# A change to a kernel

A Trainium2 kernel in Tile for eight cores. Each change is traced through the code before it is run; then its result is given, and at the end why.

## The inputs

From the reference program:

~~~python
kernel_name = 'mk_seq_preln_d2_jaxref_r8_4c7b14'
~~~

The reference program's inputs, by name, type and shape, before any split over the cores:

~~~text
L0_attn_z: bfloat16 [4, 1024, 128]
L0_attn_W_qkv: bfloat16 [384, 128]
L0_ffn_w_gate: bfloat16 [352, 128]
L0_ffn_w_up: bfloat16 [352, 128]
L0_ffn_w_down: bfloat16 [128, 352]
L1_attn_w_qkv: bfloat16 [384, 128]
L1_attn_w_out: bfloat16 [128, 128]
L1_attn_b_out: bfloat16 [128]
L1_ffn_router_w: bfloat16 [128, 8]
L1_ffn_w1: bfloat16 [8, 128, 512]
L1_ffn_w2: bfloat16 [8, 512, 128]
L1_ffn_bias: bfloat16 [1, 1, 128]
~~~

## The kernel

This version passes the check below.

~~~python
import ml_dtypes
import numpy as np
import concourse.bass as bass
import concourse.tile as tile
from concourse import mybir
F32 = mybir.dt.float32
BF = mybir.dt.bfloat16
I32 = mybir.dt.int32
U32 = mybir.dt.uint32
AF = mybir.ActivationFunctionType
OP = mybir.AluOpType
AX = mybir.AxisListType
NPBF = ml_dtypes.bfloat16
SCALE = float(1.0 / np.sqrt(np.float32(8.0)))
EPS = 1e-5
SAFE = 75.0
GROUPS = [list(range(8))]
def input_shard_spec():
    return {"L0_attn_z": (("core_a", "core_b"), None, None)}
def _consts():
    ident = np.eye(128, dtype=np.float32)
    padp = np.zeros((128, 4, 144), np.float32)
    for j in range(4):
        for g in range(4):
            for d in range(8):
                padp[32 * j + d, g, 32 * j + 8 * g + d] = 1.0
            padp[32 * j + 8, g, 128 + 4 * j + g] = 1.0
    e8 = np.zeros((128, 32), np.float32)
    e8[:, 8] = 1.0
    blk = np.zeros((128, 16), np.float32)
    for r in range(128):
        blk[r, r // 8] = 1.0
    gmask = np.zeros((128, 8), np.float32)
    jmask = np.zeros((128, 2), np.float32)
    for r in range(128):
        gmask[r, (r // 8) % 8] = 1.0
        jmask[r, (r // 32) % 2] = 1.0
    ones = np.zeros((128, 1), np.float32)
    ones[8::32] = 1.0
    io8 = np.tile(np.arange(8, dtype=np.float32)[None], (128, 1))
    big = np.concatenate([padp.reshape(128, 576), e8, blk], axis=1).astype(NPBF)
    small = np.concatenate([np.ones((128, 1)), gmask, jmask, ones, io8], axis=1).astype(np.float32)
    return ident.astype(NPBF), big, small
def _rot_tables():
    i = np.arange(4, dtype=np.float32)
    theta = (np.float32(10000.0) ** (np.float32(-2.0) * (i - np.float32(1.0)) / np.float32(8))).astype(np.float32)
    m = np.arange(1024, dtype=np.float32)
    ang = (m[:, None] * theta).astype(np.float32)
    c = np.cos(ang).astype(np.float32)
    s = np.sin(ang).astype(np.float32)
    rows = (np.arange(128) % 8) // 2
    cf = c[:, rows].T
    sf = s[:, rows].T
    out = np.zeros((2, 128, 2, 2, 512), np.float32)
    for par in range(2):
        for r in range(2):
            pr = par if r == 0 else 1 - par
            out[par, :, r, 0] = cf[:, pr::2]
            out[par, :, r, 1] = sf[:, pr::2]
    return out.astype(NPBF)
def _masks():
    k = np.arange(128)[:, None]
    q = np.arange(128)[None]
    big = np.float32(3.3e38)
    out = np.zeros((2, 128, 2, 128), np.float32)
    for par in range(2):
        out[par, :, 0] = np.where(k <= q, big, 0)
        out[par, :, 1] = np.where(k < q, big, 0) if par == 0 else np.where(k <= q, big, 0)
    return out.astype(NPBF)
def _rank_mats():
    k = np.arange(128)[:, None]
    q = np.arange(128)[None]
    strict = (k < q).astype(np.float32)
    incl = (k <= q).astype(np.float32)
    one = np.ones((128, 128), np.float32)
    out = np.zeros((8, 128, 3, 8, 128), np.float32)
    for c in range(8):
        for r in range(8):
            if r // 2 < c // 2:
                out[c, :, 0, r] = one
            if r // 2 == c // 2:
                out[c, :, 1, r] = one
                if r == c:
                    out[c, :, 2, r] = strict
                else:
                    out[c, :, 2, r] = strict if c % 2 == 0 else incl
    return out.astype(NPBF)
def kernel(tc: tile.TileContext, ins: dict, outs: list) -> None:
    nc = tc.nc
    PE, DVE, ACT, POOL, SP = nc.tensor, nc.vector, nc.scalar, nc.gpsimd, nc.sync
    out = outs[0]
    ident_np, big_np, small_np = _consts()
    ident_d = nc.inline_tensor(ident_np, name="c_ident")
    big_d = nc.inline_tensor(big_np, name="c_big")
    small_d = nc.inline_tensor(small_np, name="c_small")
    rot_d = nc.inline_tensor(_rot_tables(), name="c_rot")
    msk_d = nc.inline_tensor(_masks(), name="c_msk")
    rank_d = nc.inline_tensor(_rank_mats(), name="c_rank")
    from contextlib import ExitStack
    with ExitStack() as es:
        cp = es.enter_context(tc.tile_pool(name="cp", bufs=1))
        wk = es.enter_context(tc.tile_pool(name="wk", bufs=2))
        ep = es.enter_context(tc.tile_pool(name="ep", bufs=6))
        pp = es.enter_context(tc.tile_pool(name="pp", bufs=1, space=bass.MemoryType.PSUM))
        def ps_sc(name):
            return pp.tile([128, 2, 512], F32, tag="sc", bufs=3, name=name)
        def ps_av(name):
            return pp.tile([128, 512], F32, tag="av", bufs=1, name=name)
        def ps_ms(name):
            return pp.tile([128, 512], F32, tag="ms", bufs=1, name=name)
        ACT.preload_act_table_set("exp_and_others")
        z = ins["L0_attn_z"]
        x_all = cp.tile([128, 2, 4, 128], BF, name="x_all")
        zv = z[0].rearrange("(n p r) d -> r p n d", p=128, r=2)
        ident = cp.tile([128, 128], BF, name="ident")
        big = cp.tile([128, big_np.shape[1]], BF, name="big")
        small = cp.tile([128, small_np.shape[1]], F32, name="small")
        w0 = cp.tile([128, 3, 128], BF, name="w0")
        for h in range(2):
            for r in range(2):
                SP.dma_start(out=x_all[:, r, 2 * h : 2 * h + 2], in_=zv[r][:, 2 * h : 2 * h + 2])
        ACT.dma_start(out=ident[:], in_=ident_d[:, :])
        ACT.dma_start(out=w0[:], in_=ins["L0_attn_W_qkv"].rearrange("(c p) d -> p c d", p=128))
        SP.dma_start(out=small[:], in_=small_d[:, :])
        ACT.dma_start(out=big[:], in_=big_d[:, :])
        ident = ident[:]
        padp = big[:, 0:576].rearrange("p (g c) -> p g c", g=4)
        e8 = big[:, 576:608]
        blk16 = big[:, 608:624]
        allone = small[:, 0:1]
        gmask = small[:, 1:9]
        jmask = small[:, 9:11]
        onescol = small[:, 11:12]
        io8 = small[:, 12:20]
        pid_pe = PE.partition_id()
        par_pe = pid_pe % 2
        partner = (pid_pe + 1 - par_pe * 2).with_bounds(min_val=0, max_val=7)
        pid_sp = SP.partition_id()
        par_sp = pid_sp % 2
        wq_p = cp.tile([128, 4, 128], BF, name="wq_p")
        wk_p = cp.tile([128, 4, 128], BF, name="wk_p")
        mhalf = cp.tile([128, 4], F32, name="mhalf")
        e_t = cp.tile([128, 16], F32, name="e_t")
        vp0 = cp.tile([128, 2, 4, 16, 32], BF, name="vp0")
        negm = cp.tile([128, 4, 512], BF, name="negm")
        def ln_stats(blocks):
            nb = len(blocks)
            st = wk.tile([128, nb, 6], F32, tag=f"st{nb}", name="st")
            mv = wk.tile([128, nb, 2], F32, tag=f"mv{nb}", name="mv")
            rs = wk.tile([128, 2, nb], F32, tag=f"rs{nb}", name="rs")
            for i, b in enumerate(blocks):
                DVE.bn_stats(out=st[:, i, :], in_=b)
            for i in range(nb):
                DVE.bn_aggr(out=mv[:, i, :], in_=st[:, i, :])
            POOL.tensor_scalar(out=rs[:, 0, :], in0=mv[:, :, 1], scalar1=EPS, scalar2=None, op0=OP.add)
            POOL.tensor_tensor(out=rs[:, 1, :], in0=rs[:, 0, :], in1=mhalf[:, 0:nb], op=OP.pow)
            return mv, rs
        def ln_apply(o, x, mv, rs, i):
            DVE.tensor_scalar(
                out=o, in0=x, scalar1=mv[:, i, 0:1], scalar2=rs[:, 1, i : i + 1], op0=OP.subtract, op1=OP.mult
            )
        def fp4(x, o, cols, tag):
            nbk = cols // 16
            am = wk.tile([128, 2, nbk], F32, tag=tag + "am", name="am")
            s, inv = am[:, 0, :], am[:, 1, :]
            xb = x.rearrange("p (b k) -> p b k", k=16)
            DVE.tensor_reduce(out=s, in_=xb, axis=AX.X, op=OP.max, apply_absolute_value=True)
            DVE.tensor_scalar(out=s, in0=s, scalar1=1.0 / 6.0, scalar2=1e-12, op0=OP.mult, op1=OP.max)
            DVE.reciprocal(out=inv, in_=s)
            DVE.tensor_scalar(out=inv, in0=inv, scalar1=1.0 - 2.0**-22, scalar2=None, op0=OP.mult)
            v = wk.tile([128, cols], F32, tag=tag + "v", name="fv")
            m = wk.tile([128, cols], F32, tag=tag + "m", name="fm")
            vb = v[:].rearrange("p (b k) -> p b k", k=16)
            DVE.tensor_tensor(out=vb, in0=xb, in1=inv.unsqueeze(2).to_broadcast([128, nbk, 16]), op=OP.mult)
            DVE.tensor_scalar(
                out=m[:].bitcast(I32), in0=v[:].bitcast(I32), scalar1=0x7F800000, scalar2=None, op0=OP.bitwise_and
            )
            DVE.tensor_scalar(out=m[:], in0=m[:], scalar1=1.0, scalar2=1.5 * 2.0**22, op0=OP.max, op1=OP.mult)
            DVE.tensor_tensor(out=v[:], in0=v[:], in1=m[:], op=OP.add)
            DVE.tensor_tensor(out=v[:], in0=v[:], in1=m[:], op=OP.subtract)
            DVE.tensor_tensor(
                out=o.rearrange("p (b k) -> p b k", k=16),
                in0=vb,
                in1=s.unsqueeze(2).to_broadcast([128, nbk, 16]),
                op=OP.mult,
            )
        z0 = cp.tile([128, 2, 4, 128], BF, name="z0")
        zT = cp.tile([128, 2, 512], BF, name="zT")
        k0 = [cp.tile([128, 2, 512], BF, tag=f"k_{g}", name=f"k0_{g}") for g in range(4)]
        q0 = [cp.tile([128, 2, 512], BF, tag=f"q_{g}", name=f"q0_{g}") for g in range(4)]
        wq_c = cp.tile([128, 128], BF, name="wq_c")
        wk_c = cp.tile([128, 128], BF, name="wk_c")
        wv_c = cp.tile([128, 128], BF, name="wv_c")
        def fill_w0():
            w0t = ps_ms("w0t")
            for c in range(3):
                PE.matmul(w0t[:, c * 128 : (c + 1) * 128], lhsT=w0[:, c, :], rhs=ident, start=True, stop=True)
            wc_v = w0t[:, 0:384].rearrange("p (h w d) -> p w h d", w=3, d=8)
            wp_v = w0t[:, 0:384].rearrange("p (j g w d) -> p w g j d", j=4, g=4, w=3)
            h8 = lambda t: t[:].rearrange("p (h d) -> p h d", d=8)
            p8 = lambda t: t[:].rearrange("p g (j r) -> p g j r", j=4)[:, :, :, 0:8]
            for g in range(4):
                ACT.copy(out=p8(wk_p)[:, g], in_=wp_v[:, 1, g])
                ACT.copy(out=p8(wq_p)[:, g], in_=wp_v[:, 0, g])
            ACT.copy(out=h8(wv_c), in_=wc_v[:, 2])
            ACT.copy(out=h8(wq_c), in_=wc_v[:, 0])
            ACT.copy(out=h8(wk_c), in_=wc_v[:, 1])
        def q_proj(g, lo, hi, shift):
            qp = ps_ms("qp")
            PE.matmul(
                qp[:, lo:hi], lhsT=wq_p[:, g, :], rhs=zT[:, bass.ds(par_pe, 1), lo:hi], start=True, stop=not shift
            )
            if shift:
                PE.matmul(qp[:, lo:hi], lhsT=ident, rhs=negm[:, g, lo:hi], start=False, stop=True)
            for jp in range(2):
                DVE.tensor_scalar(
                    out=q0[g][:, jp, lo:hi], in0=qp[:, lo:hi], scalar1=jmask[:, jp : jp + 1], scalar2=None, op0=OP.mult
                )
        def k_proj(g, h, eng):
            lo, hi = h * 256, (h + 1) * 256
            kp = ps_ms("kp")
            for r in range(2):
                PE.matmul(
                    kp[:, r * 256 : (r + 1) * 256], lhsT=wk_p[:, g, :], rhs=zT[:, r, lo:hi], start=True, stop=True
                )
            kv = kp[:].rearrange("p (r c) -> p r c", r=2)
            if eng is ACT:
                ACT.activation(out=k0[g][:, :, lo:hi], in_=kv, func=AF.Identity, bias=onescol)
            else:
                DVE.tensor_scalar(out=k0[g][:, :, lo:hi], in0=kv, scalar1=onescol, scalar2=None, op0=OP.add)
        def v_proj(h):
            vps = ps_ms("vps")
            for r in range(2):
                for n in range(2):
                    c = r * 256 + n * 128
                    PE.matmul(
                        vps[:, c : c + 128],
                        lhsT=zT[:, r, (2 * h + n) * 128 : (2 * h + n + 1) * 128],
                        rhs=wv_c[:],
                        start=True,
                        stop=True,
                    )
            for r in range(2):
                DVE.tensor_copy(
                    out=vp0[:, r, 2 * h : 2 * h + 2, :, 0:8],
                    in_=vps[:, r * 256 : (r + 1) * 256].rearrange("p (n h d) -> p n h d", n=2, d=8),
                )
        bnd = cp.tile([16, 8], F32, name="bnd")
        flagi = cp.tile([1, 1], I32, name="flagi")
        def score_norms():
            for i in range(3):
                b = ps_ms("bk")
                if i < 2:
                    PE.matmul(b[:], lhsT=wk_c[:], rhs=zT[:, i, :], start=True, stop=True)
                else:
                    PE.matmul(b[:], lhsT=wq_c[:], rhs=zT[:, bass.ds(par_pe, 1), :], start=True, stop=True)
                sq = wk.tile([128, 512], BF, tag="sq", name="sq")
                DVE.tensor_copy(out=sq[:], in_=b[:])
                POOL.tensor_tensor(out=sq[:], in0=sq[:], in1=sq[:], op=OP.mult)
                nk = ps_ms("nk")
                PE.matmul(nk[0:16, :], lhsT=blk16, rhs=sq[:], start=True, stop=True)
                DVE.tensor_reduce(out=bnd[:, i : i + 1], in_=nk[0:16, :], axis=AX.X, op=OP.max)
        def score_flag():
            DVE.tensor_tensor(out=bnd[:, 3:4], in0=bnd[:, 0:1], in1=bnd[:, 1:2], op=OP.max)
            DVE.tensor_tensor(out=bnd[:, 4:5], in0=bnd[:, 3:4], in1=bnd[:, 2:3], op=OP.mult)
            DVE.tensor_scalar(
                out=bnd[:, 5:6], in0=bnd[:, 4:5], scalar1=(SAFE / SCALE) ** 2, scalar2=None, op0=OP.is_gt
            )
            bs = ps_ms("bs")
            PE.matmul(bs[0:1, 0:1], lhsT=bnd[:, 5:6], rhs=allone[0:16, :], start=True, stop=True)
            return DVE.tensor_copy(out=flagi[:], in_=bs[0:1, 0:1])
        def find_max():
            for g in range(4):
                if g > 1:
                    k_proj(g, 0, DVE)
                    k_proj(g, 1, DVE)
                q_proj(g, 0, 512, False)
                mx = wk.tile([128, 4, 128], BF, tag="mx_f", bufs=1, name="mx_f")
                DVE.memset(mx[:], 0.0)
                for n in range(4):
                    for j in range(4):
                        fs = ps_sc("fs")
                        for r in range(2):
                            PE.matmul(
                                fs[:, r, :],
                                lhsT=q0[g][32 * j : 32 * j + 32, j % 2, n * 128 : (n + 1) * 128],
                                rhs=k0[g][32 * j : 32 * j + 32, r, :],
                                start=True,
                                stop=True,
                                tile_position=(32 * j, 0),
                            )
                        DVE.tensor_reduce(
                            out=mx[:, n, 32 * j + 8 : 32 * j + 9], in_=fs[:], axis=AX.XY, op=OP.max, negate=True
                        )
                    ft = ps_ms("ft")
                    PE.matmul(ft[:, 0:128], lhsT=mx[:, n, :], rhs=ident, start=True, stop=True)
                    DVE.tensor_copy(out=negm[:, g, n * 128 : (n + 1) * 128], in_=ft[:, 0:128])
        pend = []
        def flush():
            while pend:
                pend.pop(0)()
        def pair(av, g, kt, qf, vt, n, qlo, qn, first, last, mask, after=None, into=None):
            es = []
            for jp in range(2):
                ps = ps_sc("s")
                psv = ps[:].rearrange("p a (r c) -> p a r c", r=2)
                for r in range(2):
                    for t in range(2):
                        PE.matmul(
                            psv[:, t, r, 0:qn],
                            lhsT=kt[64 * t : 64 * t + 64, r, n * 128 : (n + 1) * 128],
                            rhs=qf(jp)[64 * t : 64 * t + 64, qlo : qlo + qn],
                            start=True,
                            stop=True,
                            tile_position=(64 * t, 0),
                        )
                e = into[jp] if into else ep.tile([128, 2, 2, 256], BF, tag="e", name="e")
                ACT.activation(out=e[:, :, :, 0:qn], in_=psv[:, :, :, 0:qn], func=AF.Exp, scale=SCALE)
                if mask:
                    DVE.tensor_tensor(
                        out=e[:, :, :, 0:128],
                        in0=e[:, :, :, 0:128],
                        in1=msk[:].unsqueeze(1).to_broadcast([128, 2, 2, 128]),
                        op=OP.min,
                    )
                es.append(e)
            flush()
            def weigh():
                alo = qlo % 256
                for r in range(2):
                    for t in range(2):
                        for jp in range(2):
                            j = jp + 2 * t
                            PE.matmul(
                                av[32 * j : 32 * j + 32, alo : alo + qn],
                                lhsT=e8 if vt is None else vt[:, r, n, 4 * j + g, :],
                                rhs=es[jp][:, t, r, 0:qn],
                                start=first and r == 0,
                                stop=last and r == 1,
                                tile_position=(0, 32 * j),
                                skip_group_check=True,
                            )
                if after is not None:
                    after()
            if into is None:
                pend.append(weigh)
            return es
        def finish(av, g, ys, part=None):
            if part is None:
                DVE.tensor_copy(out=ys[:, g, :], in_=av[:, 0:256])
            else:
                DVE.tensor_tensor(out=ys[:, g, :], in0=av[:, 0:256], in1=part, op=OP.add)
        def normalise(ys, out_t):
            ps = ps_ms("op")
            for b in range(2):
                for g in range(4):
                    PE.matmul(
                        ps[:, b * 144 : (b + 1) * 144],
                        lhsT=ys[:, g, b * 128 : (b + 1) * 128],
                        rhs=padp[:, g, :],
                        start=g == 0,
                        stop=g == 3,
                    )
            pv = ps[:, 0:288].rearrange("p (b c) -> p b c", b=2)
            rd = wk.tile([128, 2, 16], F32, tag="rd", name="rd")
            DVE.reciprocal(out=rd[:], in_=pv[:, :, 128:144])
            DVE.tensor_tensor(
                out=out_t[:].rearrange("p b (h d) -> p b h d", d=8),
                in0=pv[:, :, 0:128].rearrange("p b (h d) -> p b h d", d=8),
                in1=rd[:].unsqueeze(3).to_broadcast([128, 2, 16, 8]),
                op=OP.mult,
            )
        def l0_units(s, g, ys):
            avs = []
            def one(n, into=None):
                if n == 0 and not avs:
                    avs.append(ps_av("av"))
                av = avs[0]
                return pair(
                    av, g, k0[g], lambda jp: q0[g][:, jp, :], vp0, n, s * 256, 256, n == 0, n == 3, False,
                    (lambda: finish(av, g, ys)) if n == 3 else None, into,
                )
            return [lambda into=None, n=n: one(n, into) for n in range(4)]
        def run(thunks, hooks=None, last=True):
            for i, t in enumerate(thunks):
                t()
                if hooks and i in hooks:
                    hooks[i]()
            if last:
                flush()
        def transpose2(x, tag):
            ps = ps_ms("tp")
            for b in range(2):
                PE.matmul(ps[:, b * 128 : (b + 1) * 128], lhsT=x[:, b, :], rhs=ident, start=True, stop=True)
            o = wk.tile([128, 256], BF, tag=tag, name="tps")
            DVE.tensor_copy(out=o[:], in_=ps[:, 0:256])
            return o
        hq = [cp.tile([128, 384], BF, name=f"hq{b}") for b in range(2)]
        def prep_weights():
            wqz = cp.tile([128, 1152], BF, name="wqz")
            POOL.memset(wqz[:, 1120:1152], 0.0)
            for lo, hi in ((0, 352), (352, 704), (704, 1056), (1056, 1120)):
                fp4(wall[:, lo:hi], wqz[:, lo:hi], hi - lo, "fh" if hi - lo == 352 else "fl")
            wgu = cp.tile([128, 2, 352], BF, name="wgu")
            for i in range(2):
                ps = ps_ms("wtp")
                for c in range(3):
                    PE.matmul(
                        ps[:, c * 128 : (c + 1) * 128],
                        lhsT=wqz[:, i * 384 + c * 128 : i * 384 + (c + 1) * 128],
                        rhs=ident,
                        start=True,
                        stop=True,
                    )
                DVE.tensor_copy(out=wgu[:, i, :], in_=ps[:, 0:352])
            wdt = cp.tile([128, 3, 128], BF, name="wdt")
            ps = ps_ms("wtp")
            for c in range(3):
                PE.matmul(
                    ps[:, c * 128 : (c + 1) * 128],
                    lhsT=wqz[:, 768 + c * 128 : 896 + c * 128],
                    rhs=ident,
                    start=True,
                    stop=True,
                )
            DVE.tensor_copy(out=wdt[:], in_=ps[:, 0:384].rearrange("p (c d) -> p c d", c=3))
            for b in range(2):
                POOL.memset(hq[b][:, 352:384], 0.0)
            w1t = cp.tile([128, 3, 128], BF, name="w1t")
            w1x = cp.tile([128, 2, 128], BF, name="w1x")
            ps = ps_ms("wtp")
            for c in range(3):
                PE.matmul(ps[:, c * 128 : (c + 1) * 128], lhsT=wl1[:, c, :], rhs=ident, start=True, stop=True)
            DVE.tensor_copy(out=w1t[:], in_=ps[:, 0:384].rearrange("p (c d) -> p c d", c=3))
            pv = ps[:, 0:256].rearrange("p (c h i) -> p c h i", c=2, i=2)
            xv = w1x[:].rearrange("p c (h i) -> p c h i", i=2)
            DVE.tensor_copy(out=xv[:, :, :, 0], in_=pv[:, :, :, 1])
            DVE.tensor_scalar(out=xv[:, :, :, 1], in0=pv[:, :, :, 0], scalar1=-1.0, scalar2=None, op0=OP.mult)
            wot = cp.tile([128, 128], BF, name="wot")
            ps = ps_ms("wtp")
            PE.matmul(ps[:, 0:128], lhsT=wo_n[:], rhs=ident, start=True, stop=True)
            DVE.tensor_copy(out=wot[:], in_=ps[:, 0:128])
            return wgu, wdt, w1t, w1x, wot
        x2 = [cp.tile([128, 2, 128], F32, name=f"x2_{s}") for s in range(2)]
        z3T = [cp.tile([128, 256], BF, name=f"z3T_{s}") for s in range(2)]
        z3e = [cp.tile([128, 8, 256], BF, name=f"z3e_{s}") for s in range(2)]
        kk = cp.tile([128, 2, 512], BF, name="kk")
        kr = cp.tile([128, 2, 512], BF, name="kr")
        qm = [[cp.tile([128, 1024], BF, name=f"qm_0{jp}") for jp in range(2)], None]
        qr = [[cp.tile([128, 1024], BF, name=f"qr_0{jp}") for jp in range(2)], None]
        def ffn(s, yn):
            x1 = cp.tile([128, 2, 128], F32, name=f"x1_{s}")
            normalise(yn, x1)
            DVE.tensor_tensor(out=x1[:], in0=x1[:], in1=x_own[:, 2 * s : 2 * s + 2, :], op=OP.add)
            mv, rs = ln_stats([x1[:, b, :] for b in range(2)])
            zf = wk.tile([128, 2, 128], F32, tag="zf", bufs=1, name="zf")
            for b in range(2):
                ln_apply(zf[:, b, :], x1[:, b, :], mv, rs, b)
            xq = wk.tile([128, 2, 128], BF, tag="xq", bufs=1, name="xq")
            fp4(zf[:].rearrange("p b c -> p (b c)"), xq[:].rearrange("p b c -> p (b c)"), 256, "fx")
            xqT = transpose2(xq, "xqT")
            yield
            hT = wk.tile([128, 2, 3, 128], BF, tag="hT", bufs=1, name="hT")
            gus = []
            for b in range(2):
                gu = ps_sc("gu")
                for i in range(2):
                    PE.matmul(
                        gu[:, i, 0:352],
                        lhsT=xqT[:, b * 128 : (b + 1) * 128],
                        rhs=wgu[:, i, :],
                        start=True,
                        stop=True,
                    )
                ex = wk.tile([128, 352], F32, tag="ex", name="ex")
                ACT.activation(out=ex[:], in_=gu[:, 0, 0:352], func=AF.Tanh, scale=0.5)
                gus.append((gu, ex))
            for b in range(2):
                gu, ex = gus[b]
                h = wk.tile([128, 352], F32, tag="h", name="h")
                DVE.scalar_tensor_tensor(
                    out=ex[:], in0=ex[:], scalar=1.0, in1=gu[:, 0, 0:352], op0=OP.add, op1=OP.mult
                )
                DVE.scalar_tensor_tensor(
                    out=h[:], in0=ex[:], scalar=0.5, in1=gu[:, 1, 0:352], op0=OP.mult, op1=OP.mult
                )
                gus[b] = h
            for b in range(2):
                fp4(gus[b][:], hq[b][:, 0:352], 352, "fh")
                tp = ps_ms("htp")
                for c in range(3):
                    PE.matmul(
                        tp[:, c * 128 : (c + 1) * 128],
                        lhsT=hq[b][:, c * 128 : (c + 1) * 128],
                        rhs=ident,
                        start=True,
                        stop=True,
                    )
                DVE.tensor_copy(out=hT[:, b], in_=tp[:, 0:384].rearrange("p (c d) -> p c d", c=3))
            dp = ps_ms("dp")
            for b in range(2):
                for c in range(3):
                    PE.matmul(
                        dp[:, b * 128 : (b + 1) * 128],
                        lhsT=hT[:, b, c, :],
                        rhs=wdt[:, c, :],
                        start=c == 0,
                        stop=c == 2,
                    )
            DVE.tensor_tensor(
                out=x2[s][:], in0=dp[:, 0:256].rearrange("p (b c) -> p b c", b=2), in1=x1[:], op=OP.add
            )
            mv, rs = ln_stats([x2[s][:, b, :] for b in range(2)])
            z3 = wk.tile([128, 2, 128], BF, tag="z3", bufs=1, name="z3")
            for b in range(2):
                ln_apply(z3[:, b, :], x2[s][:, b, :], mv, rs, b)
            tp = ps_ms("z3tp")
            for b in range(2):
                PE.matmul(tp[:, b * 128 : (b + 1) * 128], lhsT=z3[:, b, :], rhs=ident, start=True, stop=True)
            DVE.tensor_copy(out=z3T[s][:], in_=tp[:, 0:256])
            with tc.collective(replica_groups=GROUPS, shared_outs=[z3e[s][:]], sems=1) as cc:
                (recv,) = cc.sems
                inc = cc.remote_dma_broadcast_einops(
                    z3e[s][:], z3T[s][:], remote_sem=recv, repeat="R p f -> S p R f"
                )
                cc.wait_inc(recv, inc, acquire=[z3e[s][:]])
        qsrc = [[None, None], [None, None]]
        def l1_proj(s, r):
            src = z3T[s][:] if r == 0 else z3e[s][:, bass.ds(partner, 1), :]
            cs = slice(s * 256, (s + 1) * 256)
            lo = 0 if r == 0 else 1
            C = rot[:, r, 0, cs]
            S = rot[:, r, 1, cs]
            a = ps_ms("pa")
            for c in range(lo, 2):
                PE.matmul(a[:, c * 256 : (c + 1) * 256], lhsT=w1t[:, c, :], rhs=src, start=True, stop=True)
            DVE.tensor_copy(out=kk[:, r, cs], in_=a[:, 256:512])
            if r == 0:
                qa = wk.tile([128, 256], BF, tag="qa", name="qa")
                qb = wk.tile([128, 256], BF, tag="qb", name="qb")
                DVE.tensor_copy(out=qa[:], in_=a[:, 0:256])
            b = ps_ms("pb")
            for c in range(lo, 2):
                PE.matmul(b[:, c * 256 : (c + 1) * 256], lhsT=w1x[:, c, :], rhs=src, start=True, stop=True)
            t1 = wk.tile([128, 2, 256], BF, tag="rt1", name="rt1")
            t2 = wk.tile([128, 2, 256], BF, tag="rt2", name="rt2")
            DVE.tensor_tensor(
                out=t2[:, lo:2, :],
                in0=b[:].rearrange("p (c t) -> p c t", c=2)[:, lo:2, :],
                in1=S.unsqueeze(1).to_broadcast([128, 2 - lo, 256]),
                op=OP.mult,
            )
            DVE.tensor_tensor(out=t1[:, 1, :], in0=kk[:, r, cs], in1=C, op=OP.mult)
            DVE.tensor_tensor(out=kr[:, r, cs], in0=t1[:, 1, :], in1=t2[:, 1, :], op=OP.add)
            if r == 0:
                DVE.tensor_tensor(out=t1[:, 0, :], in0=qa[:], in1=C, op=OP.mult)
                DVE.tensor_tensor(out=qb[:], in0=t1[:, 0, :], in1=t2[:, 0, :], op=OP.add)
                qsrc[s] = [qa, qb]
            v = ps_ms("pv")
            if r == 0:
                for n in range(2):
                    PE.matmul(
                        v[:, n * 128 : (n + 1) * 128],
                        lhsT=z3T[s][:, n * 128 : (n + 1) * 128],
                        rhs=w1t[:, 2, :],
                        start=True,
                        stop=True,
                    )
            else:
                for n in range(2):
                    PE.matmul(
                        v[:, n * 128 : (n + 1) * 128],
                        lhsT=z3e[s][:, bass.ds(partner, 1), n * 128 : (n + 1) * 128],
                        rhs=w1t[:, 2, :],
                        start=True,
                        stop=True,
                    )
            DVE.tensor_copy(
                out=vp1[:, r, 2 * s : 2 * s + 2, :, 0:8],
                in_=v[:, 0:256].rearrange("p (n h d) -> p n h d", n=2, d=8),
            )
        def l1_masks(s, g, eng):
            for dst, x in zip((qm[s], qr[s]), qsrc[s]):
                for jp in range(2):
                    i = 4 * jp + g
                    eng.tensor_scalar(
                        out=dst[jp][:, g * 256 : (g + 1) * 256],
                        in0=x[:],
                        scalar1=gmask[:, i : i + 1],
                        scalar2=None,
                        op0=OP.mult,
                    )
        def l1_units(s, g, num_ns, den_ns, after):
            todo = [("den", n) for n in den_ns] + [("num", n) for n in num_ns]
            avs = []
            def one(i):
                if i == 0:
                    avs.append(ps_av("av"))
                av = avs[0]
                kind, n = todo[i]
                first, last = i == 0, i == len(todo) - 1
                den = kind == "den"
                lo = 0 if den else max(n * 128 - s * 256, 0)
                qt = qm[s] if den else qr[s]
                pair(
                    av, g, kk if den else kr,
                    lambda jp: qt[jp][:, g * 256 : (g + 1) * 256],
                    None if den else vp1, n, lo, 256 - lo, first, last, not den and n >= 2 * s,
                    (lambda: after(av, g)) if last else None,
                )
            return [lambda i=i: one(i) for i in range(len(todo))]
        fin = [cp.tile([128, 2, 128], BF, name=f"fin_{s}") for s in range(2)]
        fall = [cp.tile([128, 8, 2, 128], BF, name=f"fall_{s}") for s in range(2)]
        x3b = [cp.tile([128, 2, 128], F32, name=f"x3b_{s}") for s in range(2)]
        z4T = [None, None]
        oh = cp.tile([128, 4, 2, 8], BF, name="oh")
        pk = cp.tile([128, 4, 2], F32, name="pk")
        def post_attn(s, yn):
            yt = wk.tile([128, 2, 128], BF, tag="yt", bufs=1, name="yt")
            normalise(yn, yt)
            yT = transpose2(yt, "yT")
            ops = ps_ms("wo")
            for b in range(2):
                PE.matmul(
                    ops[:, b * 128 : (b + 1) * 128],
                    lhsT=yT[:, b * 128 : (b + 1) * 128],
                    rhs=wot[:],
                    start=True,
                    stop=True,
                )
            ps = ops[:, 0:256].rearrange("p (b c) -> p b c", b=2)
            x3 = cp.tile([128, 2, 128], F32, name=f"x3_{s}")
            DVE.tensor_tensor(
                out=x3[:], in0=x2[s][:], in1=bo[:].unsqueeze(1).to_broadcast([128, 2, 128]), op=OP.add
            )
            DVE.tensor_tensor(out=x3[:], in0=ps, in1=x3[:], op=OP.add)
            DVE.tensor_tensor(
                out=x3b[s][:], in0=x3[:], in1=mb[:].unsqueeze(1).to_broadcast([128, 2, 128]), op=OP.add
            )
            mv, rs = ln_stats([x3[:, b, :] for b in range(2)])
            z4 = wk.tile([128, 2, 128], BF, tag="z4", bufs=1, name="z4")
            for b in range(2):
                ln_apply(z4[:, b, :], x3[:, b, :], mv, rs, b)
            z4T[s] = transpose2(z4, "z4T")
            lp = ps_ms("lp")
            for b in range(2):
                PE.matmul(
                    lp[:, b * 8 : (b + 1) * 8],
                    lhsT=z4T[s][:, b * 128 : (b + 1) * 128],
                    rhs=rw[:],
                    start=True,
                    stop=True,
                )
            lg = wk.tile([128, 2, 8], F32, tag="lg", name="lg")
            DVE.tensor_copy(out=lg[:], in_=lp[:, 0:16].rearrange("p (b e) -> p b e", b=2))
            v8 = wk.tile([128, 2, 8], F32, tag="v8", name="v8")
            ix = wk.tile([128, 2, 8], U32, tag="ix", name="ix")
            for b in range(2):
                DVE.max(out=v8[:, b, :], in_=lg[:, b, :])
                DVE.max_index(out=ix[:, b, :], in_max=v8[:, b, :], in_values=lg[:, b, :])
            ixf = wk.tile([128, 2, 8], F32, tag="ixf", name="ixf")
            DVE.tensor_copy(out=ixf[:], in_=ix[:])
            DVE.tensor_tensor(
                out=oh[:, 2 * s : 2 * s + 2],
                in0=io8.unsqueeze(1).unsqueeze(1).to_broadcast([128, 2, 2, 8]),
                in1=ixf[:, :, 0:2].unsqueeze(3).to_broadcast([128, 2, 2, 8]),
                op=OP.is_equal,
            )
            DVE.tensor_tensor(
                out=d8[:, 2 * s : 2 * s + 2, :],
                in0=v8[:],
                in1=v8[:, :, 0:1].to_broadcast([128, 2, 8]),
                op=OP.subtract,
            )
            POOL.tensor_tensor(
                out=d8[:, 2 * s : 2 * s + 2, :].rearrange("p b e -> p (b e)"),
                in0=e_t[:],
                in1=d8[:, 2 * s : 2 * s + 2, :].rearrange("p b e -> p (b e)"),
                op=OP.pow,
            )
            sm = wk.tile([128, 2], F32, tag="smx", name="smx")
            DVE.tensor_reduce(out=sm[:], in_=d8[:, 2 * s : 2 * s + 2, :], axis=AX.X, op=OP.add)
            DVE.reciprocal(out=sm[:], in_=sm[:])
            DVE.tensor_tensor(
                out=pk[:, 2 * s : 2 * s + 2, :],
                in0=d8[:, 2 * s : 2 * s + 2, 0:2],
                in1=sm[:].unsqueeze(2).to_broadcast([128, 2, 2]),
                op=OP.mult,
            )
        d8 = cp.tile([128, 4, 8], F32, name="d8")
        hTm = [[None] * 8, [None] * 8]
        def moe_up(s):
            for e in range(8):
                ps = ps_sc("mu")
                for c in range(4):
                    PE.matmul(
                        ps[:, c // 2, (c % 2) * 256 : (c % 2) * 256 + 256],
                        lhsT=w1s[:, e, c * 128 : (c + 1) * 128],
                        rhs=z4T[s][:],
                        start=True,
                        stop=True,
                    )
                hT = cp.tile([128, 4, 256], BF, tag=f"k_{e}" if s == 0 and e < 4 else f"hm_{s}_{e}", name=f"hm_{s}_{e}")
                ACT.activation(
                    out=hT[:], in_=ps[:].rearrange("p a (b t) -> p (a b) t", b=2), func=AF.Gelu_apprx_tanh
                )
                hTm[s][e] = hT
        gate = cp.tile([128, 4, 8], F32, name="gate")
        def gating():
            ohg = cp.tile([128, 8, 64], BF, name="ohg")
            ohf = oh[:].rearrange("p n k e -> p (n k e)")
            with tc.collective(replica_groups=GROUPS, shared_outs=[ohg[:]], sems=1) as cc:
                (recv,) = cc.sems
                inc = cc.remote_dma_broadcast_einops(ohg[:], ohf, remote_sem=recv, repeat="R p f -> S p R f")
                cc.wait_inc(recv, inc, acquire=[ohg[:]])
            rk = ps_ms("rk")
            for i in range(3):
                for r in range(8):
                    PE.matmul(
                        rk[:, i * 64 : (i + 1) * 64],
                        lhsT=rkm[:, i, r, :],
                        rhs=ohg[:, r, :],
                        start=r == 0,
                        stop=r == 7,
                    )
            pre = wk.tile([128, 4, 16], F32, tag="pre", bufs=1, name="pre")
            DVE.tensor_reduce(
                out=pre[:, 0, :], in_=rk[:, 0:64].rearrange("p (n c) -> p c n", n=4), axis=AX.X, op=OP.add
            )
            for n in range(3):
                DVE.tensor_tensor(
                    out=pre[:, n + 1, :], in0=pre[:, n, :], in1=rk[:, 64 + n * 16 : 80 + n * 16], op=OP.add
                )
            pf = pre[:].rearrange("p n c -> p (n c)")
            DVE.tensor_tensor(out=pf, in0=pf, in1=rk[:, 128:192], op=OP.add)
            kp_ = wk.tile([128, 4, 2, 8], F32, tag="kept", bufs=1, name="kept")
            DVE.scalar_tensor_tensor(
                out=kp_[:].rearrange("p n k e -> p (n k e)"),
                in0=pf,
                scalar=512.0,
                in1=ohf,
                op0=OP.is_lt,
                op1=OP.mult,
            )
            DVE.tensor_tensor(
                out=kp_[:], in0=kp_[:], in1=pk[:].unsqueeze(3).to_broadcast([128, 4, 2, 8]), op=OP.mult
            )
            DVE.tensor_tensor(out=gate[:], in0=kp_[:, :, 0, :], in1=kp_[:, :, 1, :], op=OP.add)
        def moe_down(s):
            for half in range(2):
                if half:
                    two = ps_sc("md")
                    ps = [two[:, b, :] for b in range(2)]
                else:
                    ps = [ps_ms("md")[:], ps_av("md")[:]]
                for b in range(2):
                    for i in range(4):
                        for c in range(4):
                            PE.matmul(
                                ps[b][:, i * 128 : (i + 1) * 128],
                                lhsT=hTm[s][half * 4 + i][:, c, b * 128 : (b + 1) * 128],
                                rhs=w2s[:, half * 4 + i, c, :],
                                start=c == 0,
                                stop=c == 3,
                            )
                for i in range(4):
                    for b in range(2):
                        e = half * 4 + i
                        DVE.scalar_tensor_tensor(
                            out=fin[s][:, b, :] if e == 7 else x3b[s][:, b, :],
                            in0=ps[b][:, i * 128 : (i + 1) * 128],
                            scalar=gate[:, 2 * s + b, e : e + 1],
                            in1=x3b[s][:, b, :],
                            op0=OP.mult,
                            op1=OP.add,
                        )
            with tc.collective(replica_groups=GROUPS, shared_outs=[fall[s][:]], sems=1) as cc:
                (recv,) = cc.sems
                inc = cc.remote_dma_broadcast_einops(
                    fall[s][:].rearrange("p r b d -> p r (b d)"),
                    fin[s][:].rearrange("p b d -> p (b d)"),
                    remote_sem=recv,
                    repeat="R p f -> S p R f",
                )
                cc.wait_inc(recv, inc, acquire=[fall[s][:]])
            ov = out.rearrange("b (n p r) d -> b p r n d", p=128, r=2)
            for b in range(4):
                (SP if b % 2 else ACT).dma_start(
                    out=ov[b][:, :, 2 * s : 2 * s + 2, :], in_=fall[s][:, 2 * b : 2 * b + 2, :, :]
                )
        def ys_tile():
            return wk.tile([128, 4, 256], BF, tag="yn", name="yn")
        ysw = ys_tile()
        EN = mybir.EngineType
        def vp0_fill(n):
            POOL.memset(vp0[:, :, n], 0.0)
            return POOL.memset(vp0[:, :, n, :, 8:9], 1.0)
        def blocks(h):
            return [(r, n) for r in range(2) for n in (2 * h, 2 * h + 1)]
        def normed(h, lns):
            zt = ps_sc("zt")
            for i, (r, n) in enumerate(blocks(h)):
                ln_apply(z0[:, r, n, :], x_all[:, r, n, :], *lns[h], i)
                PE.matmul(zt[:, r, (n % 2) * 128 : (n % 2 + 1) * 128], lhsT=z0[:, r, n, :], rhs=ident, start=True, stop=True)
            return zt
        with tc.manual_schedule(engines={EN.PE, EN.DVE, EN.Activation, EN.Pool}):
            POOL.memset(mhalf[:], -0.5)
            POOL.memset(wk_p[:], 0.0)
            POOL.memset(wq_p[:], 0.0)
            vp0_fill(0)
            lns = []
            for h in range(2):
                lns.append(ln_stats([x_all[:, r, n, :] for r, n in blocks(h)]))
            for n in range(1, 4):
                vp0_fill(n)
            POOL.memset(e_t[:], float(np.e))
            a_pool = POOL.memset(negm[:], 0.0)
            fill_w0()
            zt = normed(0, lns)
            ACT.copy(out=zT[:, :, 0:256], in_=zt[:, :, 0:256])
            k_proj(0, 0, ACT)
            q_proj(0, 0, 256, False)
            us = l0_units(0, 0, ysw)
            es = [us[0]()]
            zt = normed(1, lns)
            v_proj(0)
            DVE.tensor_copy(out=zT[:, :, 256:512], in_=zt[:, :, 0:256])
            es.append(us[1]())
            k_proj(0, 1, DVE)
            v_proj(1)
            es.append(us[2]())
            k_proj(1, 0, DVE)
            q_proj(1, 0, 256, False)
            score_norms()
            es.append(us[3]())
            k_proj(1, 1, DVE)
            a_dve = score_flag()
            unsafe = nc.values_load(flagi[0:1, 0:1], min_val=0, max_val=16)
            with tc.If(unsafe > 0):
                kept = pend[:]
                pend.clear()
                find_max()
                for g in range(2):
                    q_proj(g, 0, 256, True)
                for n in range(3):
                    us[n]()
                flush()
                us[3](es[3])
                pend[:] = kept
        with tc.issue_after(a_dve.ins), tc.issue_after(a_pool.ins):
            x_own = cp.tile([128, 4, 128], BF, name="x_own")
            SP.dma_start(out=x_own[:], in_=zv[bass.ds(par_sp, 1)].rearrange("r p n d -> p (r n) d"))
            wall = cp.tile([128, 1120], BF, name="wall")
            vp1 = cp.tile([128, 2, 4, 16, 32], BF, name="vp1")
            POOL.memset(wall[96:128, 256:384], 0.0)
            POOL.memset(wall[96:128, 640:768], 0.0)
            POOL.memset(vp1[:], 0.0)
            for i, nm_ in enumerate(("L0_ffn_w_gate", "L0_ffn_w_up")):
                w = ins[nm_]
                SP.dma_start(
                    out=wall[:, i * 384 : i * 384 + 256].rearrange("p (c d) -> p c d", c=2),
                    in_=w[0:256, :].rearrange("(c p) d -> p c d", p=128),
                )
                SP.dma_start(out=wall[0:96, i * 384 + 256 : i * 384 + 384], in_=w[256:352, :])
            SP.dma_start(out=wall[:, 768:1120], in_=ins["L0_ffn_w_down"][:, :])
            wl1 = cp.tile([128, 3, 128], BF, name="wl1")
            SP.dma_start(out=wl1[:], in_=ins["L1_attn_w_qkv"].rearrange("(c p) d -> p c d", p=128))
            wo_n = cp.tile([128, 128], BF, name="wo_n")
            SP.dma_start(out=wo_n[:], in_=ins["L1_attn_w_out"][:, :])
            bo = cp.tile([128, 128], BF, name="bo")
            SP.dma_start(out=bo[:], in_=ins["L1_attn_b_out"][:].partition_broadcast(128))
            mb = cp.tile([128, 128], BF, name="mb")
            SP.dma_start(out=mb[:], in_=ins["L1_ffn_bias"].rearrange("a b d -> (a b d)").partition_broadcast(128))
            rot = cp.tile([128, 2, 2, 512], BF, name="rot")
            SP.dma_start(out=rot[:], in_=rot_d[bass.ds(par_sp, 1)].rearrange("o p r t c -> p (o r) t c"))
            msk = cp.tile([128, 2, 128], BF, name="msk")
            SP.dma_start(out=msk[:], in_=msk_d[bass.ds(par_sp, 1)].rearrange("o p r c -> p (o r) c"))
            rw = cp.tile([128, 8], BF, name="rw")
            SP.dma_start(out=rw[:], in_=ins["L1_ffn_router_w"][:, :])
            w1s = cp.tile([128, 8, 512], BF, name="w1s")
            w2s = cp.tile([128, 8, 4, 128], BF, name="w2s")
            SP.dma_start(out=w1s[:], in_=ins["L1_ffn_w1"].rearrange("e h f -> h e f"))
            SP.dma_start(out=w2s[:], in_=ins["L1_ffn_w2"].rearrange("e (c p) h -> p e c h", p=128))
            rkm = cp.tile([128, 3, 8, 128], BF, name="rkm")
            SP.dma_start(out=rkm[:], in_=rank_d[bass.ds(pid_sp, 1)].rearrange("o p t r c -> p (o t) r c"))
        for g in range(1, 4):
            if g > 1:
                k_proj(g, 0, DVE)
                k_proj(g, 1, DVE)
                q_proj(g, 0, 256, True)
            run(l0_units(0, g, ysw), last=g == 3)
        for g in range(4):
            q_proj(g, 256, 512, True)
        with tc.issue_after(a_dve.ins), tc.issue_after(a_pool.ins):
            wgu, wdt, w1t, w1x, wot = prep_weights()
        f = ffn(0, ysw)
        next(f)
        ysw = ys_tile()
        run([t for g in range(4) for t in l0_units(1, g, ysw)], {4: lambda: next(f, None)})
        l1_proj(0, 0)
        l1_masks(0, 0, DVE)
        for g in range(1, 4):
            l1_masks(0, g, POOL)
        l1_proj(0, 1)
        f = ffn(1, ysw)
        next(f)
        part = cp.tile([128, 4, 256], F32, name="part")
        def save(av, g):
            DVE.tensor_copy(out=part[:, g, :], in_=av[:, 0:256])
        run([t for g in range(4) for t in l1_units(0, g, [0, 1], [0, 1], save)], {5: lambda: next(f, None)})
        qm[1] = [cp.tile([128, 1024], BF, tag=f"q_{jp}", name=f"qm_1{jp}") for jp in range(2)]
        qr[1] = [cp.tile([128, 1024], BF, tag=f"q_{2 + jp}", name=f"qr_1{jp}") for jp in range(2)]
        l1_proj(1, 0)
        l1_proj(1, 1)
        ysw = ys_tile()
        run([t for g in range(4) for t in l1_units(0, g, [], [2, 3], lambda av, g: finish(av, g, ysw, part[:, g, :]))])
        for g in range(4):
            l1_masks(1, g, POOL)
        post_attn(0, ysw)
        ysb = ys_tile()
        run([t for g in range(4) for t in l1_units(1, g, [0, 1, 2, 3], [0, 1, 2, 3], lambda av, g: finish(av, g, ysb))])
        post_attn(1, ysb)
        moe_up(0)
        moe_up(1)
        gating()
        moe_down(0)
        moe_down(1)
~~~

## The check

Each version is built for the chip and then run in the instruction-level simulator with its race detector on. The run must end, and the outputs must be finite and agree with the reference within bounds. A version can fail by a data race, a semaphore race, a deadlock, NaN or inf, wrong values, a read of memory that it has not written, or a refusal by the build. The simulator fills memory that was never written with NaN and refuses most reads of bytes that still belong to an earlier tile. Tile gives a tile its slot at its first write; tiles of one tag take their slots in the order in which the code first writes them, while other ready work may be reordered; a deadlock over slots is found when the kernel is built. The race detector takes semaphore waits and drains, with what follows from them, as order. Queue order serves between TensorE's matmuls and transposes, except in the row-tile case below; on another engine it does not order a compute instruction's write after an earlier compute instruction's read, whatever the distance. It also counts as data races, when nothing orders them, two engines on one PSUM bank and 32-partition quadrant, reads included; two matmuls from different row tiles of one tiling mode into one bank and quadrant; and two Pool instructions in which different Q7 cores both read or both write the same 16 partitions, the cores being counted from each operand's start partition. A wait on an engine's compute instruction covers its earlier compute instructions. Most reads of SBUF or PSUM bytes last written under another tensor's name are refused, padding included.

## Change 1, to the kernel above

~~~diff
--- before.py
+++ after.py
@@ -13,7 +13,7 @@
 NPBF = ml_dtypes.bfloat16
 SCALE = float(1.0 / np.sqrt(np.float32(8.0)))
 EPS = 1e-5
-SAFE = 75.0
+SAFE = 72.0
 GROUPS = [list(range(8))]
 def input_shard_spec():
     return {"L0_attn_z": (("core_a", "core_b"), None, None)}
@@ -205,8 +205,8 @@
             ACT.copy(out=h8(wv_c), in_=wc_v[:, 2])
             ACT.copy(out=h8(wq_c), in_=wc_v[:, 0])
             ACT.copy(out=h8(wk_c), in_=wc_v[:, 1])
-        def q_proj(g, lo, hi, shift):
-            qp = ps_ms("qp")
+        def q_proj(g, lo, hi, shift, alloc=ps_ms):
+            qp = alloc("qp")
             PE.matmul(
                 qp[:, lo:hi], lhsT=wq_p[:, g, :], rhs=zT[:, bass.ds(par_pe, 1), lo:hi], start=True, stop=not shift
             )
@@ -247,19 +247,20 @@
                 )
         bnd = cp.tile([16, 8], F32, name="bnd")
         flagi = cp.tile([1, 1], I32, name="flagi")
-        def score_norms():
-            for i in range(3):
-                b = ps_ms("bk")
-                if i < 2:
-                    PE.matmul(b[:], lhsT=wk_c[:], rhs=zT[:, i, :], start=True, stop=True)
-                else:
-                    PE.matmul(b[:], lhsT=wq_c[:], rhs=zT[:, bass.ds(par_pe, 1), :], start=True, stop=True)
-                sq = wk.tile([128, 512], BF, tag="sq", name="sq")
-                DVE.tensor_copy(out=sq[:], in_=b[:])
-                POOL.tensor_tensor(out=sq[:], in0=sq[:], in1=sq[:], op=OP.mult)
-                nk = ps_ms("nk")
-                PE.matmul(nk[0:16, :], lhsT=blk16, rhs=sq[:], start=True, stop=True)
-                DVE.tensor_reduce(out=bnd[:, i : i + 1], in_=nk[0:16, :], axis=AX.X, op=OP.max)
+        sqs = [None] * 3
+        def score_squares(i):
+            b = ps_ms("bk")
+            if i < 2:
+                PE.matmul(b[:], lhsT=wk_c[:], rhs=zT[:, i, :], start=True, stop=True)
+            else:
+                PE.matmul(b[:], lhsT=wq_c[:], rhs=zT[:, bass.ds(par_pe, 1), :], start=True, stop=True)
+            sqs[i] = wk.tile([128, 512], BF, tag="sq", bufs=3, name="sq")
+            DVE.tensor_copy(out=sqs[i][:], in_=b[:])
+            return POOL.tensor_tensor(out=sqs[i][:], in0=sqs[i][:], in1=sqs[i][:], op=OP.mult)
+        def score_norms(i):
+            nk = ps_ms("nk")
+            PE.matmul(nk[0:16, :], lhsT=blk16, rhs=sqs[i][:], start=True, stop=True)
+            DVE.tensor_reduce(out=bnd[:, i : i + 1], in_=nk[0:16, :], axis=AX.X, op=OP.max)
         def score_flag():
             DVE.tensor_tensor(out=bnd[:, 3:4], in0=bnd[:, 0:1], in1=bnd[:, 1:2], op=OP.max)
             DVE.tensor_tensor(out=bnd[:, 4:5], in0=bnd[:, 3:4], in1=bnd[:, 2:3], op=OP.mult)
@@ -271,9 +272,6 @@
             return DVE.tensor_copy(out=flagi[:], in_=bs[0:1, 0:1])
         def find_max():
             for g in range(4):
-                if g > 1:
-                    k_proj(g, 0, DVE)
-                    k_proj(g, 1, DVE)
                 q_proj(g, 0, 512, False)
                 mx = wk.tile([128, 4, 128], BF, tag="mx_f", bufs=1, name="mx_f")
                 DVE.memset(mx[:], 0.0)
@@ -370,11 +368,11 @@
                 in1=rd[:].unsqueeze(3).to_broadcast([128, 2, 16, 8]),
                 op=OP.mult,
             )
-        def l0_units(s, g, ys):
+        def l0_units(s, g, ys, alloc=ps_av):
             avs = []
             def one(n, into=None):
                 if n == 0 and not avs:
-                    avs.append(ps_av("av"))
+                    avs.append(alloc("av"))
                 av = avs[0]
                 return pair(
                     av, g, k0[g], lambda jp: q0[g][:, jp, :], vp0, n, s * 256, 256, n == 0, n == 3, False,
@@ -819,33 +817,48 @@
             zt = normed(0, lns)
             ACT.copy(out=zT[:, :, 0:256], in_=zt[:, :, 0:256])
             k_proj(0, 0, ACT)
-            q_proj(0, 0, 256, False)
-            us = l0_units(0, 0, ysw)
-            es = [us[0]()]
             zt = normed(1, lns)
+            q_proj(0, 0, 256, False, ps_av)
+            us = [l0_units(0, g, ysw) for g in range(4)]
+            us[0][0]()
+            DVE.tensor_copy(out=zT[:, :, 256:512], in_=zt[:, :, 0:256])
+            k_proj(0, 1, DVE)
             v_proj(0)
-            DVE.tensor_copy(out=zT[:, :, 256:512], in_=zt[:, :, 0:256])
-            es.append(us[1]())
-            k_proj(0, 1, DVE)
+            us[0][1]()
             v_proj(1)
-            es.append(us[2]())
             k_proj(1, 0, DVE)
+            us[0][2]()
             q_proj(1, 0, 256, False)
-            score_norms()
-            es.append(us[3]())
             k_proj(1, 1, DVE)
-            a_dve = score_flag()
+            us[0][3]()
+            us[1][0]()
+            for i in range(3):
+                a_pool = score_squares(i)
+                if i == 2:
+                    k_proj(2, 0, DVE)
+                us[1][i + 1]()
+            k_proj(2, 1, DVE)
+            q_proj(2, 0, 256, False)
+            us[2][0]()
+            for i in range(3):
+                score_norms(i)
+                if i == 2:
+                    a_dve = score_flag()
+                    k_proj(3, 0, DVE)
+                    k_proj(3, 1, DVE)
+                    q_proj(3, 0, 256, False)
+                held = us[2][i + 1]()
             unsafe = nc.values_load(flagi[0:1, 0:1], min_val=0, max_val=16)
             with tc.If(unsafe > 0):
                 kept = pend[:]
                 pend.clear()
                 find_max()
+                for g in range(4):
+                    q_proj(g, 0, 256, True)
                 for g in range(2):
-                    q_proj(g, 0, 256, True)
-                for n in range(3):
-                    us[n]()
-                flush()
-                us[3](es[3])
+                    run(l0_units(0, g, ysw, ps_ms))
+                run(us[2][0:3])
+                us[2][3](held)
                 pend[:] = kept
         with tc.issue_after(a_dve.ins), tc.issue_after(a_pool.ins):
             x_own = cp.tile([128, 4, 128], BF, name="x_own")
@@ -883,12 +896,7 @@
             SP.dma_start(out=w2s[:], in_=ins["L1_ffn_w2"].rearrange("e (c p) h -> p e c h", p=128))
             rkm = cp.tile([128, 3, 8, 128], BF, name="rkm")
             SP.dma_start(out=rkm[:], in_=rank_d[bass.ds(pid_sp, 1)].rearrange("o p t r c -> p (o t) r c"))
-        for g in range(1, 4):
-            if g > 1:
-                k_proj(g, 0, DVE)
-                k_proj(g, 1, DVE)
-                q_proj(g, 0, 256, True)
-            run(l0_units(0, g, ysw), last=g == 3)
+        run(us[3])
         for g in range(4):
             q_proj(g, 256, 512, True)
         with tc.issue_after(a_dve.ins), tc.issue_after(a_pool.ins):
@@ -896,7 +904,7 @@
         f = ffn(0, ysw)
         next(f)
         ysw = ys_tile()
-        run([t for g in range(4) for t in l0_units(1, g, ysw)], {4: lambda: next(f, None)})
+        run([t for g in range(4) for t in l0_units(1, g, ysw)], {5: lambda: next(f, None)})
         l1_proj(0, 0)
         l1_masks(0, 0, DVE)
         for g in range(1, 4):
~~~

### Trace

1. Hunks in order.
- `SAFE` goes from 75 to 72: a constant.
- `q_proj` gains `alloc`: PSUM tag "ms" or "av".
- `score_norms` splits into `score_squares(i)` and `score_norms(i)`; tag "sq" goes to `bufs=3`.
- `find_max` loses two `k_proj` calls for g > 1.
- `l0_units` gains `alloc`: "av" or "ms".
- The manual block runs g = 0, 1, 2 of layer 0 before the flag is tested. The branch replays them, and `a_pool` is rebound.
- The loop over g = 1..3 becomes `run(us[3])`.
- The second layer-0 run fires its hook at 5, not 4.

2. Space. "sq" is 512 bf16 = 1024 B a slot, so the growth is 1024 B. The total is near the limit, so in bytes with 32 B padding:
- "cp": 47,712 up to `wot`; x2 to qr 23,552 (71,264); x1, fin, fall, x3b, oh, pk, x3, d8 15,648 (86,912); 12 unshared "hm" tiles 24,576; gate, ohg 1,152 (112,640); x_own to rkm 40,160; part 4,096. Sum 156,896.
- "wk": LN stats 576, fp4 buffers 11,456, mx_f 1,024, sq 3,072, the rest 24,896. Sum 41,024.
- "ep": 6 × 2,048 = 12,288.

The total is 210,208. The Trainium skill's SBUF page gives about 208 KiB usable, so about 2,600 B stay free. PSUM is unchanged: 3×2 + 1 + 1 = 8 banks.

3. `q_proj(0, 0, 256, False, ps_av)`: does "qp" in the single av bank collide with the accumulator? `avs.append(alloc("av"))` runs in `us[0][0]()`, but the first write is in `weigh`, flushed by `us[0][1]()`. Both DVE reads of qp come earlier in program order, and Tile makes the new tile's first write wait for them. PE write, DVE read and PE write of that bank are thus ordered.

4. Slots of "sc". zt0 takes slot 0 and zt1 slot 1. zt0's reader, the ACT copy, precedes `us[0][0]`, whose two score tiles take slots 2 and 0. zt1's reader, `DVE.tensor_copy(out=zT[:, :, 256:512]...)`, comes after them but before `us[0][1]`. No tile needs a slot whose release lies later in the code: three live at most.

5. First reads of projected data, by trip.
- `us[0][0]` and `us[0][1]` read k0[0] columns 0:256, from `k_proj(0, 0, ACT)`.
- `us[0][1]` flushes weigh n=0, which reads vp0 block 0; `v_proj(0)` stands just before.
- `us[0][2]` reads columns 256:384, from `k_proj(0, 1, DVE)`, which follows the zT copy. Its flush reads vp0 block 1.
- `us[0][3]` flushes weigh n=2, covered by `v_proj(1)`.
- `us[1][0]` follows `q_proj(1, ...)` and both `k_proj(1, ...)`.
- `us[2][0]` follows `k_proj(2, 0)` (trip i == 2 of the squares), `k_proj(2, 1)` and `q_proj(2, ...)`.
- g = 3 is projected in the last norm trip, before `run(us[3])`.

Every read has its writer under the same name.

6. Handover of av between groups. `us[1][0]()` calls `ps_av` while g=0's tile still has a pending weigh. In that call, `flush()` runs weigh(0,3), then `finish` copies to ysw[:,0]. The new tile is first written by weigh(1,0), inside `us[1][1]`. Its slot is released by the earlier DVE copy. The same pattern holds at `us[2][0]` and, after the branch, at `us[3][0]`.

7. The squares. Trips 0, 1, 2 write bk to ms, copy to `sqs[i]`, square on Pool; norms read `sqs[0..2]` later. All three live together, which is what three slots hold; with two, the third write would wait on a later read. Between them `k_proj` and `q_proj` use ms, each finished by its DVE read. `bnd` columns 0..2 are all written before `score_flag`, which stands in trip i == 2 after `score_norms(2)`. Pool squares start at partition 0 and work in place, so each core stays on its own 16 partitions.

8. Shift. Groups 2 and 3 once used `shift=True` with negm either zero or found. In the safe case negm is `memset` to 0.0, so `False` gives the same numbers. In the branch `for g in range(4): q_proj(g, 0, 256, True)` redoes all four. `find_max` no longer projects k for g > 1, but steps 5's calls did, before the branch.

9. Branch, "e" slots. At entry `held` keeps 2 of 6, since weigh(2,3) is pending; weigh(2,2) was flushed in `us[2][3]()`, so 4 are free. Replay makes 8 + 8 + 6 tiles. Does it stall? Pair n takes 2 while pair n−1's 2 wait, then `flush()` frees those: four at once. Slots come from a free pool, and the earlier version likewise held two tiles while six more were made. So it does not stall.

10. Branch, accumulators. Groups 0 and 1 take `ps_ms`: av still holds g=2's open tile, so a new av tile would have been stuck. Within each `run` no other ms tile is created (`pair` uses only sc), and `last=True` flushes and finishes. For g=2, `us[2]` finds `avs` filled and reuses its tile. n=0 has `start=True` on r == 0, once per 32-partition quadrant and bank; by the PSUM page that clears the bits and overwrites, discarding the unshifted sums. n = 1, 2 add. `us[2][3](held)` rewrites the held exponentials and appends nothing. `pend[:] = kept` restores weigh(2,3), which adds block 3 and finishes into ysw[:,2] on either path.

11. Could overflow before the branch show up? Groups 0 to 2 are exponentiated unshifted. The limit of 72 bounds the scaled score product from the norms, and exp(72) fits bf16 and fp32 with room for sums. Beyond 72 the branch overwrites ysw 0 and 1, av and held, though an inf formed before it could still show up. Whether the drawn inputs reach 72 is not printed; the score bound is now only stricter.

12. `a_pool` is now the third Pool square and `a_dve` the flag copy. `issue_after` adds NoSync edges from later-traced instructions only, so no cycle forms. `wall`, `vp1` and `msk` are unused by layer 0, whose `mask` is False.

13. Tail. `run(us[3])` flushes weigh(2,3), then all of g=3, before `ffn(0, ysw)` reads ysw. Columns 256:512 of q0 are still projected with the shift. The hook at 5 moves the second half of `ffn` one unit later; x2 and z3T are still written before `l1_proj(0, 0)`.

14. No fault was found. The riskiest access is the replay of g=2 into the open av tile with `held` rewritten; `avs` being non-empty, `start=first and r == 0` and `pend[:] = kept` close it. What remains is SBUF headroom of some 2.6 KB and the builder's treatment of tiles that cross the branch, both alike in kind to the earlier version. The forecast is a pass.

Verdict before the run: it passes the check (chance of passing: 79 in 100).

### Result

The version passed the check.

## Why change 1 passed

A near version deadlocked:

~~~text
concourse.bass_interp.DeadlockException: Deadlock detected!
Tile av_365 (needed by I-408, InstMatmult from kernel.py::332) is waiting for a slot of tag 'av' (without tag= or offset=, a tile's tag is its name) of pool 'pp' (bufs=1); all of that tag's slots are held by av_253.
If the tiles on a line above must be live at the same time, raise bufs= for their tag or give some of them another tag.
Core 0, ins I-409, InstMatmult from kernel.py::332 deadlocked waiting for instruction I-408, InstMatmult from kernel.py::332 to start in instruction I-409
[cut]
~~~

From that version to this one:

~~~diff
--- before.py
+++ after.py
@@ -369,9 +369,9 @@
                 op=OP.mult,
             )
-        def l0_units(s, g, ys):
+        def l0_units(s, g, ys, alloc=ps_av):
             avs = []
             def one(n, into=None):
                 if n == 0 and not avs:
-                    avs.append(ps_av("av"))
+                    avs.append(alloc("av"))
                 av = avs[0]
                 return pair(
@@ -856,8 +856,7 @@
                 for g in range(4):
                     q_proj(g, 0, 256, True)
-                for g in range(3):
-                    for n in range(4 if g < 2 else 3):
-                        us[g][n]()
-                flush()
+                for g in range(2):
+                    run(l0_units(0, g, ysw, ps_ms))
+                run(us[2][0:3])
                 us[2][3](held)
                 pend[:] = kept
~~~

A tile gives up its slot only after its last accessor, wherever in the code that stands. Tag "av" has one slot (`bufs=1`). Groups 0, 1 and 2 take it in turn before the branch, so nothing inside `tc.If` may touch the tiles of groups 0 and 1 again.

The near version replayed `us[g][n]()` with the old closures. Their `avs` was already filled, so `if n == 0 and not avs` made no new tile and the branch wrote group 0's old accumulator. That tile could then not be released before the branch. Group 1's first weighing matmul stands before the branch and needs the same slot. The message shows this: av_365 waits for tag 'av' with `bufs=1`, held by av_253. The message does not name the groups, but tiles of one tag are first written in code order, so these are the tiles of groups 1 and 0.

`run(l0_units(0, g, ysw, ps_ms))` builds closures with an empty `avs` and takes "ms", so the last access of groups 0 and 1's av tiles is the `finish` copy before the branch. Only group 2's open tile crosses it, through `run(us[2][0:3])` in the branch and the kept weigh(2,3) after it; `us[2][3](held)` rewrites the exponentials and leaves that tile alone. Its next claimant, group 3, comes after the join. The wait rule comes from the message, the late accessor from the code. The near version gave no program, so nothing reached a chip.

The trace in hindsight. The forecast was right. Step 10 decided it: "Groups 0 and 1 take `ps_ms`", with group 2's tile reused because its `avs` is filled. Its reason, that a new av tile in the branch would have been stuck, is sound by the code but not run; the near version failed otherwise, by writing group 0's old tile there. Step 6 had the handover, "released by the earlier DVE copy", without asking whether the branch touches that tile again. One remark in step 12 is too wide: `wall` holds layer 0's FFN weights, so it is unused only by layer 0's attention; the verdict does not rest on it. The sums recount: 156,896 + 41,024 + 12,288 = 210,208, with about 2,600 left. The pass settles the doubts on SBUF room and on tiles that cross the branch, as far as the build goes. Whether the drawn inputs enter the branch remains unprinted.

To carry over. When a branch replays stored closures, check which tile each one captured: a late write into a finished tile of a `bufs=1` tag keeps its slot, and if that write cannot be moved ahead of the next tile's first write, the build deadlocks.
